# A change to a kernel

A Trainium2 kernel in Tile for eight cores. Each change is traced through the code before it is run; then its result is given, and at the end why.

## The inputs

From the reference program:

~~~python
kernel_name = 'mk_xattn_seq_d1_seqx_r4_edb9d5'
~~~

The reference program's inputs, by name, type and shape, before any split over the cores:

~~~text
x: bfloat16 [8, 256, 256]
ctx_1024: bfloat16 [8, 256, 256]
mask_BxSxS2_fk0: bfloat16 [8, 256, 256]
L0_xattn_Wq: bfloat16 [256, 256]
L0_xattn_bq: bfloat16 [256]
L0_xattn_Wk: bfloat16 [256, 256]
L0_xattn_bk: bfloat16 [256]
L0_xattn_Wv: bfloat16 [256, 256]
L0_xattn_bv: bfloat16 [256]
L0_xattn_Wo: bfloat16 [256, 256]
L0_xattn_bo: bfloat16 [256]
L0_xattn_Wg: bfloat16 [256, 256]
L0_xattn_bg: bfloat16 [256]
L0_xattn_W1: bfloat16 [1024, 256]
L0_xattn_b1: bfloat16 [1024]
L0_xattn_W2: bfloat16 [256, 1024]
L0_xattn_b2: bfloat16 [256]
L0_xattn_g1: bfloat16 [256]
L0_xattn_be1: bfloat16 [256]
L0_xattn_g2: bfloat16 [256]
L0_xattn_be2: bfloat16 [256]
~~~

## The kernel

This version passes the check below.

~~~python
from contextlib import ExitStack
import concourse.bass as bass
import concourse.tile as tile
from concourse import mybir
from concourse.masks import make_identity
from concourse.libnrt import CoreAddress, get_dma_mask_from_physical
from concourse.replica_groups import logical_to_physical_core_id
F32 = mybir.dt.float32
BF = mybir.dt.bfloat16
ACT = mybir.ActivationFunctionType
ALU = mybir.AluOpType
ENG = mybir.EngineType
PFX = "L0_xattn_"
GROUPS = [list(range(8))]
LOW, MIN_RC, MAX_RC = 1.0e-34, 1.0e-34, 1.0e33
SHIFT = -74.0
def mask_to_rank0(rank):
    return get_dma_mask_from_physical(logical_to_physical_core_id(rank, 0), logical_to_physical_core_id(0, 0))
def input_shard_spec():
    b = (("core_a", "core_b", "hbm"), None, None)
    return {"x": b, "ctx_1024": b, "mask_BxSxS2_fk0": b}
def kernel(tc, ins, outs):
    nc = tc.nc
    out = outs[0]
    W = {k: ins[PFX + k] for k in ("Wq", "bq", "Wk", "bk", "Wv", "bv", "Wo", "bo", "Wg", "bg", "W1", "b1", "W2", "b2", "g1", "be1", "g2", "be2")}
    with ExitStack() as st:
        cp = st.enter_context(tc.sbuf_pool(name="const", bufs=1))
        wk = st.enter_context(tc.sbuf_pool(name="work", bufs=2))
        pp = st.enter_context(tc.sbuf_pool(name="pexp", bufs=4))
        ps = st.enter_context(tc.psum_pool(name="ps", bufs=1))
        res = cp.tile([128, 2, 256], BF, name="res")
        with tc.manual_schedule(engines={ENG.Pool, ENG.PE, ENG.Activation, ENG.DVE}):
            last, good, redo = compute(nc, tc, ins, W, cp, wk, pp, ps, res)
        tc.hold_ready_signals(GROUPS, behind=last.ins)
        res2 = cp.tile([128, 2, 256], BF, name="res2")
        ok = nc.values_load(good[0:1, 0:1], min_val=0, max_val=1)
        with tc.If(ok < 1):
            redo(res2)
        fine = nc.values_load(good[0:1, 0:1], engines=(ENG.Pool, ENG.SP), min_val=0, max_val=1)
        with tc.If(fine < 1):
            nc.sync.dma_start(out=res[:], in_=res2[:])
        every = [cp.tile([128, 8, 256], BF, name=f"every{s}") for s in range(2)]
        n_inc = sum(bin(mask_to_rank0(r)).count("1") for r in range(1, 8))
        with tc.collective(replica_groups=GROUPS, shared_outs=[e[:] for e in every], sems=2) as cc:
            for arm in tc.SwitchCoreId([ENG.Pool, ENG.SP], n=512):
                rank = arm.logical % 8
                if rank == 0:
                    cc.wait_entry_barrier(synchronizes=[e[:] for e in every])
                    nc.sync.dma_start(out=out[0].rearrange("(s p) d -> p s d", p=128), in_=res[:])
                    for s in range(2):
                        cc.wait_inc(cc.sems[s], n_inc, acquire=[every[s][:]])
                        nc.sync.dma_start(out=out[1:8, s * 128:(s + 1) * 128, :].rearrange("b p d -> p b d"), in_=every[s][:, 1:8, :])
                else:
                    base = arm.logical - rank
                    tp = logical_to_physical_core_id(base, arm.node_id_4)
                    tgt = CoreAddress.from_physical(tp)
                    for s in range(2):
                        cc.remote_dma(every[s][:, rank, :], res[:, s, :], remote_sem=cc.sems[s], pid=tgt.pnc, routing_id=tgt.rid,
                                      dma_engine_mask=get_dma_mask_from_physical(arm.pa.phys, tp))
def compute(nc, tc, ins, W, cp, wk, pp, ps, res):
    V, A, P, T = nc.vector, nc.scalar, nc.gpsimd, nc.tensor
    mm = T.matmul
    x_sb = cp.tile([128, 2, 256], BF, name="x_sb")
    nc.sync.dma_start(out=x_sb[:, 0, :], in_=ins["x"][0, :128, :])
    A.dma_start(out=x_sb[:, 1, :], in_=ins["x"][0, 128:, :])
    m_sb = cp.tile([128, 2, 256], BF, name="m_sb")
    A.preload_act_table_set("natural_log_exp_and_others")
    A.dma_start(out=m_sb[:], in_=ins["mask_BxSxS2_fk0"][0].rearrange("(s p) t -> p s t", p=128))
    WT = {}
    for n, src, kk, oo in (("Wq", W["Wq"][:, :], 2, 256), ("Wk", W["Wk"][:, :], 2, 256), ("Wv", W["Wv"][:, :], 2, 256), ("Wo", W["Wo"][:, :], 2, 256),
                           ("ctx", ins["ctx_1024"][0], 2, 256), ("Wg", W["Wg"][:, :], 2, 256), ("W1", W["W1"][:, :], 2, 1024)):
        WT[n] = cp.tile([128, kk, oo], BF, name=n + "T")
        nc.sync.dma_start_transpose(out=WT[n][:], in_=src)
    count = [0]
    def bank(i, shape, dt, name):
        count[0] += 1
        return ps.tile(shape, dt, name=f"{name}_{count[0]}", offset=int(2048 * i))
    z = cp.tile([128, 128], BF, name="z")
    V.memset(z[:], 0.0)
    def keep_busy(*widths, b=0):
        wps = bank(b, [128, 4, 128], F32, "wps")
        for w in widths:
            mm(wps[:, :w, :], lhsT=z[:], rhs=z[:, None, :].to_broadcast([128, w, 128]), start=True, stop=True)
    keep_busy(4, 4, 4, 4, 4, 4, 2)
    iot = cp.tile([128, 8], mybir.dt.int32, name="iot")
    P.iota(iot[:], pattern=[[-16, 8]], base=0, channel_multiplier=1)
    par = [cp.tile([n, 128], BF, name=f"par{g}") for g, n in enumerate((4, 12, 128))]
    V.memset(par[2][:], 0.0)
    bt = cp.tile([128, 1792], BF, name="bt")
    V.memset(bt[:], 0.0)
    BO = {"bv": 0, "bo": 256, "b2": 512, "b1": 768}
    rows = {"g1": (0, 0), "be1": (0, 2), "bq": (2, 0), "g2": (1, 0), "be2": (1, 2), "b1": (1, 4)}
    def load_par(n):
        g, r = rows[n]
        P.dma_start(out=par[g][r:r + W[n].shape[0] // 128, :], in_=W[n][:].rearrange("(k p) -> k p", p=128))
    def load_bias(n):
        P.dma_start(out=bt[0:1, BO[n]:BO[n] + W[n].shape[0]], in_=W[n][:].rearrange("(o d) -> o d", o=1))
    for n in ("g1", "be1", "bq"):
        load_par(n)
    ident = cp.tile([128, 128], BF, name="ident")
    make_identity(nc, ident[:])
    va = cp.tile([128, 2, 16, 17], BF, name="va")
    low = cp.tile([128, 8, 17], BF, name="low")
    def pool_loads(names):
        for n in names:
            if n == "bg":
                P.dma_start(out=bt[1:2, 256:512], in_=W["bg"][:].rearrange("(o d) -> o d", o=1))
            elif n in rows:
                load_par(n)
            else:
                load_bias(n)
    def pool_constants():
        P.memset(va[:, :, :, 16:17], 1.0)
        P.memset(low[:], 0.0)
        P.memset(low[0:1, :, 16:17], LOW)
    pool_loads(("bv",))
    pm = cp.tile([128, 8], F32, name="pm")
    ge = cp.tile([128, 8], F32, name="ge")
    V.tensor_scalar(ge[:], iot[:], 0, None, op0=ALU.is_ge)
    V.tensor_scalar(pm[:], iot[:], 15, None, op0=ALU.is_le)
    V.tensor_tensor(pm[:], pm[:], ge[:], op=ALU.mult)
    par_eo = cp.tile([128, 2], F32, name="par_eo")
    V.tensor_reduce(par_eo[:], pm[:].rearrange("p (g e) -> p e g", e=2), axis=mybir.AxisListType.X, op=ALU.add)
    c_neg1e9 = cp.tile([128, 1], F32, name="c_neg1e9")
    V.memset(c_neg1e9[:], -1.0e9)
    c_eps = cp.tile([128, 1], F32, name="c_eps")
    V.memset(c_eps[:], 1e-5)
    ones = cp.tile([128, 128], BF, name="ones")
    V.memset(ones[:], 1.0)
    over = cp.tile([128, 1], BF, name="over")
    V.memset(over[:], -1.0 / 128)
    sel2 = cp.tile([128, 128], BF, name="sel2")
    def bias(ps, n):
        mm(ps, lhsT=sel2[:], rhs=bt[:, BO[n]:BO[n] + 256], start=True, stop=False)
    def biasT(ps, n, o, first):
        mm(ps, lhsT=bt[:, BO[n] + o:BO[n] + o + 128], rhs=sel2[:, :ps.shape[-1]], start=first, stop=False)
    mv = cp.tile([128, 2, 2], F32, name="mv1")
    st1 = cp.tile([128, 2, 6], F32, name="st1")
    rstd1 = cp.tile([128, 2, 1], F32, name="rstd1")
    def ln1_stats(s):
        V.bn_stats(st1[:, s, :], x_sb[:, s, :])
    def ln1_aggr(s):
        V.bn_aggr(mv[:, s, :], st1[:, s, :])
        A.activation(rstd1[:, s, :], mv[:, s, 1:2], ACT.Ln, bias=c_eps[:], scale=1.0)
    def ln1_exp(s):
        A.activation(rstd1[:, s, :], rstd1[:, s, :], ACT.Exp, scale=-0.5)
    mneg = cp.tile([128, 2, 256], BF, name="mneg")
    ln1_stats(0)
    V.tensor_scalar(sel2[:], iot[:, 0:1].to_broadcast([128, 128]), 1, None, op0=ALU.is_le)
    ln1_aggr(0)
    ln1_exp(0)
    ln1_stats(1)
    ln1_aggr(1)
    pool_loads(("bo", "bg", "g2", "be2", "b1"))
    for n in ("b1", "b2"):
        nc.sync.dma_start(out=bt[0:1, BO[n]:BO[n] + W[n].shape[0]], in_=W[n][:].rearrange("(o d) -> o d", o=1))
    WT["W2"] = cp.tile([128, 8, 256], BF, name="W2T")
    nc.sync.dma_start_transpose(out=WT["W2"][:], in_=W["W2"][:, :])
    pool_constants()
    wT = cp.tile([128, 2, 256], BF, name="wT")
    mq_ps = bank(4, [128, 516], BF, "mq_ps")
    mT_ps = mq_ps[:, 0:512].rearrange("p (q t s) -> p q t s", q=2, t=2)
    def turn_mask(q):
        for t in range(2):
            T.transpose(mT_ps[:, q, t, :], m_sb[:, q, t * 128:(t + 1) * 128], ident[:])
    prm = [cp.tile([128, n], F32, name=f"prm{g}") for g, n in enumerate((4, 12, 2))]
    pps = [None, None, None]
    def tr_prm(g):
        n = par[g].shape[0]
        if g == 2:
            pps[g] = bank(1, [128, 4], F32, "xs")[:]
            mm(pps[g][:, 2:4], lhsT=par[g][:], rhs=ident[:, 0:2], start=True, stop=True)
            return
        pps[g] = bank(5 - g, [128, n], BF, "pps")[:]
        T.transpose(pps[g], par[g][:], ident[:n, :n])
    def make_prm(g):
        if g == 0:
            A.activation(prm[g][:], pps[g], ACT.Identity)
        else:
            V.tensor_copy(prm[g][:], pps[g][:, 2:4] if g == 2 else pps[g])
    def col(n, i):
        g, r = rows[n]
        return prm[g][:, r + i:r + i + 1]
    tr_prm(0)
    keep_busy(3)
    make_prm(0)
    ln1_exp(1)
    seen = cp.tile([128, 4], F32, name="seen")
    A.activation(seen[:], prm[0][:], ACT.Identity)
    xh = cp.tile([128, 2, 256], BF, name="xh")
    psT = [[bank(6 - 4 * s + k, [128, 128], BF, "psT") for k in range(2)] for s in range(2)]
    xnT = cp.tile([128, 2, 256], BF, name="xnT")
    kT = cp.tile([128, 2, 256], BF, name="kT")
    qm = cp.tile([128, 2, 2, 256], BF, name="qm")
    def ln1(s):
        V.tensor_scalar(xh[:, s, :], x_sb[:, s, :], mv[:, s, 0:1], rstd1[:, s, :], op0=ALU.subtract, op1=ALU.mult)
    def ln1_turn(s):
        for k in range(2):
            T.transpose(psT[s][k][:], xh[:, s, k * 128:(k + 1) * 128], ident[:])
    def ln1_evac(s, k):
        if k == 0:
            A.activation(xnT[:, 0, s * 128:(s + 1) * 128], psT[s][0][:], ACT.Identity, bias=col("be1", 0), scale=col("g1", 0))
        else:
            V.tensor_scalar(xnT[:, 1, s * 128:(s + 1) * 128], psT[s][1][:], col("g1", 1), col("be1", 1), op0=ALU.mult, op1=ALU.add)
    def proj(o, n, m, ss=slice(0, 256)):
        for k in range(2):
            mm(o, lhsT=WT[n][:, k, m * 128:(m + 1) * 128], rhs=xnT[:, k, ss], start=(k == 0), stop=(k == 1))
    def proj_k(o, m, ss=slice(0, 256), start=True, stop=False):
        for k in range(2):
            mm(o, lhsT=WT["Wk"][:, k, m * 128:(m + 1) * 128], rhs=xnT[:, k, ss], start=start and k == 0, stop=stop and k == 1)
    def mean_off(o, m, start=False, stop=True):
        for k in range(2):
            mm(o, lhsT=WT["Wk"][:, k, m * 128:(m + 1) * 128], rhs=xm[:, k:k + 1].to_broadcast([128, o.shape[-1]]),
               start=start and k == 0, stop=stop and k == 1)
    xg = cp.tile([128, 2], F32, name="xg")
    xm = cp.tile([128, 2], BF, name="xm")
    ln1(0)
    ln1_turn(0)
    tr_prm(2)
    for k in range(2):
        mm(pps[2][:, k:k + 1], lhsT=xh[:, 0, k * 128:(k + 1) * 128], rhs=over[:], start=True, stop=True)
    turn_mask(0)
    ln1(1)
    ln1_turn(1)
    ln1_evac(0, 0)
    ln1_evac(0, 1)
    make_prm(2)
    V.tensor_tensor(xg[:], pps[2][:, 0:2], prm[0][:, 0:2], op=ALU.mult)
    V.tensor_tensor(xm[:], xg[:], prm[0][:, 2:4], op=ALU.subtract)
    ln1_evac(1, 0)
    ln1_evac(1, 1)
    q00 = bank(0, [128, 128], F32, "q")
    q1 = bank(7, [128, 256], F32, "q")
    k0 = [bank((5, 1)[t], [128, 128], F32, "k") for t in range(2)]
    kq = bank(6, [128, 384], F32, "kq")
    k1, q01 = kq[:, 0:256], kq[:, 256:384]
    proj(q00[:], "Wq", 0, slice(0, 128))
    def make_qm(m, q, s0, n):
        V.scalar_tensor_tensor(qm[:, m, :, s0:s0 + n], q[:, None, :].to_broadcast([128, 2, n]), col("bq", m),
                               par_eo[:, :, None].to_broadcast([128, 2, n]), op0=ALU.add, op1=ALU.mult)
    make_qm(0, q00[:], 0, 128)
    proj_k(k0[0][:], 0, slice(0, 128))
    mean_off(k0[0][:], 0)
    turn_mask(1)
    A.activation(kT[:, 0, 0:128], k0[0][:], ACT.Identity)
    A.activation(wT[:].rearrange("p t (q s) -> p q t s", q=2), mT_ps[:], ACT.Exp, bias=c_neg1e9[:], scale=1.0e9)
    proj_k(k0[1][:], 0, slice(128, 256))
    mean_off(k0[1][:], 0)
    proj(q1[:], "Wq", 1)
    vps = bank(7, [128, 2, 256], F32, "v_")
    def make_v(t):
        bias(vps[:, t, :], "bv")
        for k in range(2):
            mm(vps[:, t, :], lhsT=xnT[:, k, t * 128:(t + 1) * 128], rhs=WT["Wv"][:, k, :], start=False, stop=(k == 1))
    V.tensor_copy(kT[:, 0, 128:256], k0[1][:])
    make_qm(1, q1[:, 0:128], 0, 128)
    scs, pvs, pw = {}, {}, {}
    ON_PE = (3, 7)
    SPLIT = {7: (5, 7)}
    PAIR = (2, 4, 2, 5, 0, 2, 0)
    def scores(*pieces, ts=(0, 1)):
        for c, i in pieces:
            if 0 not in ts:
                continue
            scs.setdefault(c, [None, None])
            if c in SPLIT:
                scs[c][i] = bank(SPLIT[c][i], [128, 2, 2, 128], F32, "sc")[:]
            elif c == 0:
                if i == 0:
                    sc = [bank(2 - 2 * t, [128, 2, 512], F32, "sc") for t in range(2)]
                    scs[c] = [[sc[t][:, i, 0:256] for t in range(2)] for i in range(2)] + [sc]
            elif i == 0:
                sc = bank(PAIR[c], [128, 2, 2, 2, 128], F32, "sc")
                scs[c] = [sc[:, 0], sc[:, 1], sc]
        for t in ts:
            for c, i in pieces:
                s, m, r = c // 4, c % 4 // 2, 64 * (c % 2) + 32 * i
                mm(scs[c][i][t].rearrange("p (e s) -> p e s", e=2) if c == 0 else scs[c][i][:, t], lhsT=kT[r:r + 32, m, t * 128:(t + 1) * 128], rhs=qm[r:r + 32, m, :, s * 128:(s + 1) * 128],
                   start=c not in ON_PE or t == 0, stop=c not in ON_PE)
    def mask_on_pe(c, halves=(0, 1)):
        s = c // 4
        for i in halves:
            for t in range(2):
                mm(scs[c][i][:, t], lhsT=mneg[:, s, t * 128:(t + 1) * 128], rhs=ident[:, None, :].to_broadcast([128, 2, 128]),
                   start=False, stop=(t == 1))
    def fill(s, n):
        for _ in range(n):
            mm(X[s]["pr"][:], lhsT=z[:], rhs=x_sb[:, s, :], start=False, stop=False)
    def expo(c):
        pw[c] = pp.tile([128, 2, 4, 128], BF, name="p")
        if c == 0:
            for t in range(2):
                A.activation(pw[c][:, t].rearrange("p (i e) s -> p i (e s)", i=2), scs[c][2][t][:, :, 0:256], ACT.Exp, bias=SHIFT, scale=0.25)
        elif c in SPLIT:
            for i in range(2):
                A.activation(pw[c][:, :, 2 * i:2 * i + 2], scs[c][i], ACT.Exp, bias=SHIFT, scale=0.25)
        else:
            A.activation(pw[c][:].rearrange("p t (i e) s -> p i t (e s)", i=2), scs[c][2][:].rearrange("p i t e s -> p i t (e s)"),
                         ACT.Exp, bias=SHIFT, scale=0.25)
    masked = {}
    def mul(c, ts=slice(0, 2), eng=V, js=slice(0, 4)):
        if c not in masked:
            masked[c] = pp.tile([128, 2, 4, 128], BF, name="pw")
        w, s = masked[c], c // 4
        return eng.tensor_tensor(w[:, ts, js], pw[c][:, ts, js], wT[:, ts, None, s * 128:(s + 1) * 128].to_broadcast(
            [128, ts.stop - ts.start, js.stop - js.start, 128]), op=ALU.mult)
    def pv0(s, half):
        t = bank(((7, 6), (2, 0))[s][half], [128, 8, 17], F32, "pv")
        mm(t[:], lhsT=sel2[:], rhs=low[:], start=True, stop=False)
        pvs[s, half] = t[:]
    def pvm(c, js=range(4), ts=(0, 1), end=True):
        s, c4 = c // 4, c % 4
        p = masked.get(c, pw[c])
        for j in js:
            for t in ts:
                h = 4 * c4 + j
                last = end and j == 3 and t == 1 and c4 % 2 == 1
                mm(pvs[s, h // 8][:, h % 8, :], lhsT=p[:, t, j, :], rhs=va[:, t, h, :], start=False, stop=last)
    X = [{}, {}]
    def pre(s, half):
        ss = slice(s * 128, (s + 1) * 128)
        if half == 0:
            X[s]["pr"] = bank(4 - s, [128, 256], F32, "pr")
            bias(X[s]["pr"][:], "bo")
            mm(X[s]["pr"][:], lhsT=ident[:], rhs=x_sb[:, s, :], start=False, stop=False)
        else:
            for k in range(2):
                mm(X[s]["pr"][:], lhsT=WT["ctx"][:, k, ss], rhs=WT["Wg"][:, k, :], start=False, stop=False)
    def norm(s, halves=(0, 1), between=lambda: None):
        if 0 in halves:
            X[s]["o"] = wk.tile([128, 16, 16], BF, name="o")
            X[s]["rc"] = wk.tile([128, 16, 1], F32, name="rc")
        o, rc = X[s]["o"], X[s]["rc"]
        pieces = [(slice(8 * i, 8 * i + 8), pvs[s, i]) for i in halves]
        for hs, pv in pieces:
            V.reciprocal(rc[:, hs], pv[:, :, 16:17])
            between()
            V.tensor_tensor(o[:, hs], pv[:, :, 0:16], rc[:, hs].to_broadcast([128, hs.stop - hs.start, 16]), op=ALU.mult)
    def oT(s, ks=(0, 1)):
        if 0 in ks:
            X[s]["oT_ps"] = [None, None]
            X[s]["oT"] = wk.tile([128, 2, 128], BF, name="oT")
            if s == 0:
                X[s]["oT_both"] = bank(6, [128, 2, 128], BF, "oT_ps")
        of = X[s]["o"][:].rearrange("p h d -> p (h d)")
        for k in ks:
            X[s]["oT_ps"][k] = X[s]["oT_both"][:, k, :] if s == 0 else bank((2, 0)[k], [128, 128], BF, "oT_ps")[:]
            T.transpose(X[s]["oT_ps"][k], of[:, k * 128:(k + 1) * 128], ident[:])
    def oT_evac(s, ks=(0, 1)):
        if s == 0:
            V.tensor_copy(X[s]["oT"][:], X[s]["oT_both"][:])
            return
        for k in ks:
            if k == 0:
                A.activation(X[s]["oT"][:, k], X[s]["oT_ps"][k], ACT.Identity)
            else:
                V.tensor_copy(X[s]["oT"][:, k], X[s]["oT_ps"][k])
    def wo(s, ks=(0, 1)):
        for k in ks:
            mm(X[s]["pr"][:], lhsT=X[s]["oT"][:, k, :], rhs=WT["Wo"][:, k, :], start=False, stop=(k == 1))
    def stats(s):
        st6 = X[s]["st6"] = wk.tile([128, 6], F32, name="st6")
        V.bn_stats(st6[:], X[s]["pr"][:])
    def aggr(s):
        X[s]["mv"] = wk.tile([128, 2], F32, name="mv2")
        V.bn_aggr(X[s]["mv"][:], X[s]["st6"][:])
    def rstd(s):
        r = X[s]["rstd"] = wk.tile([128, 1], F32, name="rstd")
        A.activation(r[:], X[s]["mv"][:, 1:2], ACT.Ln, bias=c_eps[:], scale=1.0)
        A.activation(r[:], r[:], ACT.Exp, scale=-0.5)
    def center(s):
        t = X[s]["t2c"] = wk.tile([128, 256], BF, name="t2c")
        if s == 0:
            nm = wk.tile([128, 1], F32, name="nm")
            P.tensor_scalar(nm[:], X[s]["mv"][:, 0:1], -1.0, None, op0=ALU.mult)
            A.activation(t[:], X[s]["pr"][:], ACT.Identity, bias=nm[:], scale=1.0)
        else:
            for k in range(2):
                kc = slice(k * 128, (k + 1) * 128)
                V.tensor_scalar(t[:, kc], X[s]["pr"][:, kc], X[s]["mv"][:, 0:1], None, op0=ALU.subtract)
    def diag(s):
        d = X[s]["dg"] = wk.tile([128, 128], BF, name="dg")
        V.tensor_scalar(d[:], ident[:], X[s]["rstd"][:], None, op0=ALU.mult)
    def lT(s):
        X[s]["lT_ps"] = [None, None]
        for k in range(2):
            X[s]["lT_ps"][k] = bank((7, 5)[k], [128, 128], F32, "lT")[:]
            mm(X[s]["lT_ps"][k], lhsT=X[s]["t2c"][:, k * 128:(k + 1) * 128], rhs=X[s]["dg"][:], start=True, stop=True)
    def lT_evac(s):
        l = X[s]["lT"] = [wk.tile([128, 128], BF, name=f"lTs{k}") for k in range(2)]
        A.activation(l[0][:], X[s]["lT_ps"][0], ACT.Identity, bias=col("be2", 0), scale=col("g2", 0))
        V.tensor_scalar(l[1][:], X[s]["lT_ps"][1], col("g2", 1), col("be2", 1), op0=ALU.mult, op1=ALU.add)
    PIECES = [(b, range(2 * i, 2 * i + 2)) for i, b in enumerate((6, 1, 2, 0))], [(b, range(f, f + 1)) for f, b in enumerate((6, 1, 2, 0, 7, 5, 6, 1))]
    def hidden(s, i):
        if i == 0:
            X[s]["hp"], X[s]["hT"] = {}, {}
        b, fs = PIECES[s][i]
        X[s]["hp"][i] = bank(b, [128, len(fs), 128], F32, "hp")[:]
        X[s]["hT"][i] = wk.tile([128, len(fs), 128], BF, name=f"hT{s}_{i}")
    def ffn1_bias(s, i):
        hidden(s, i)
        for j, f in enumerate(PIECES[s][i][1]):
            biasT(X[s]["hp"][i][:, j, :], "b1", f * 128, j == 0)
    def ffn1(s, i, ks=(0, 1)):
        if s == 1:
            hidden(s, i)
        fs = PIECES[s][i][1]
        for j, f in enumerate(fs):
            for k in ks:
                mm(X[s]["hp"][i][:, j, :], lhsT=WT["W1"][:, k, f * 128:(f + 1) * 128], rhs=X[s]["lT"][k][:],
                   start=(s == 1 and k == 0), stop=(k == 1 and f == fs[-1]))
    def relu(s, i, on_act):
        h, t = X[s]["hp"][i], X[s]["hT"][i]
        b1 = col("b1", i)
        if s == 0 and on_act:
            A.activation(t[:], h, ACT.Relu)
        elif s == 0:
            V.tensor_scalar(t[:], h, 0.0, None, op0=ALU.max)
        elif on_act:
            A.activation(t[:, 0, :], h[:, 0, :], ACT.Relu, bias=b1, scale=1.0)
        else:
            V.tensor_scalar(t[:, 0, :], h[:, 0, :], b1, 0.0, op0=ALU.add, op1=ALU.max)
    def ffn2_bias(s):
        mm(X[s]["pr"][:], lhsT=sel2[:], rhs=bt[:, BO["b2"]:BO["b2"] + 256], start=False, stop=False, skip_group_check=True)
    def ffn2(s, i, last=False):
        for j, f in enumerate(PIECES[s][i][1]):
            mm(X[s]["pr"][:], lhsT=X[s]["hT"][i][:, j, :], rhs=WT["W2"][:, f, :], start=False,
               stop=(last and f == PIECES[s][i][1][-1]), skip_group_check=True)
    def final(s, res=res):
        A.activation(res[:, s, :], X[s]["pr"][:], ACT.Identity)
    off = cp.tile([128, 2, 16], BF, name="off")
    good = cp.tile([1, 1], mybir.dt.int32, name="good")
    def check(s):
        r = X[s]["rc"][:].rearrange("p h o -> p (h o)")
        c = wk.tile([128, 16], F32, name="clamped")
        P.tensor_scalar(c[:], r, MIN_RC, MAX_RC, op0=ALU.max, op1=ALU.min)
        return P.tensor_tensor(off[:, s, :], c[:], r, op=ALU.subtract)
    def verdict():
        n = bank(5, [128, 32], F32, "n")
        mm(n[:], lhsT=ones[:], rhs=off[:].rearrange("p s h -> p (s h)"), start=True, stop=True)
        tot = wk.tile([1, 1], F32, name="tot")
        def decide():
            V.tensor_reduce(tot[:], n[0:1, :], axis=mybir.AxisListType.X, op=ALU.add)
            P.tensor_scalar(good[:], tot[:], 0.0, None, op0=ALU.is_equal)
        return decide
    def redo(res2):
        bk = wk.tile([2, 128], BF, name="bk")
        nc.sync.dma_start(out=bk[:], in_=W["bk"][:].rearrange("(k p) -> k p", p=128))
        bps = bank(0, [128, 2], BF, "bps")
        T.transpose(bps[:], bk[:], ident[:2, :2])
        bkc = wk.tile([128, 2], F32, name="bkc")
        V.tensor_copy(bkc[:], bps[:])
        kf = wk.tile([128, 2, 256], BF, name="kf")
        for m in range(2):
            k_ = bank(1 + m, [128, 256], F32, "kf")
            for k in range(2):
                mm(k_[:], lhsT=WT["Wk"][:, k, m * 128:(m + 1) * 128], rhs=xnT[:, k, :], start=(k == 0), stop=(k == 1))
            V.tensor_scalar(kf[:, m, :], k_[:], bkc[:, m:m + 1], None, op0=ALU.add)
        for s in range(2):
            pv = bank(7, [128, 16, 17], F32, "pv")
            pvs[s, 0], pvs[s, 1] = pv[:, 0:8], pv[:, 8:16]
            for c in range(4):
                sc = bank(2 * (c % 2), [128, 4, 256], F32, "scx")
                for j in range(4):
                    h = 4 * c + j
                    mm(sc[:, j, :], lhsT=qm[h % 8 // 2 * 32:h % 8 // 2 * 32 + 32, h // 8, h % 2, s * 128:(s + 1) * 128],
                       rhs=kf[h % 8 // 2 * 32:h % 8 // 2 * 32 + 32, h // 8, :], start=(j % 2 == 0), stop=False)
                for j in range(4):
                    mm(sc[:, j, :], lhsT=ident[:], rhs=mneg[:, s, :], start=False, stop=(j % 2 == 1))
                nmax = wk.tile([128, 4], F32, name="nmax")
                V.tensor_reduce(nmax[:], sc[:], axis=mybir.AxisListType.X, op=ALU.max)
                V.tensor_scalar(nmax[:], nmax[:], -0.25, None, op0=ALU.mult)
                p = wk.tile([128, 4, 256], BF, name="pf")
                pT_ps = bank(4 + c % 2, [128, 2, 4, 128], BF, "pT")
                for j in range(4):
                    A.activation(p[:, j, :], sc[:, j, :], ACT.Exp, bias=nmax[:, j:j + 1], scale=0.25)
                    for t in range(2):
                        T.transpose(pT_ps[:, t, j, :], p[:, j, t * 128:(t + 1) * 128], ident[:])
                pw[0] = wk.tile([128, 2, 4, 128], BF, name="pTs")
                V.tensor_copy(pw[0][:], pT_ps[:])
                for j in range(4):
                    h = 4 * c + j
                    for t in range(2):
                        mm(pv[:, h, :], lhsT=pw[0][:, t, j, :], rhs=va[:, t, h, :], start=(h == 0 and t == 0), stop=(h == 15 and t == 1))
            rest(s, res2)
    def rest(s, res2):
        X[s] = {}
        norm(s)
        pre(s, 0)
        pre(s, 1)
        oT(s)
        oT_evac(s)
        wo(s)
        stats(s)
        aggr(s)
        rstd(s)
        center(s)
        diag(s)
        lT(s)
        lT_evac(s)
        for i in range(len(PIECES[s])):
            if s == 0:
                ffn1_bias(s, i)
            ffn1(s, i)
            relu(s, i, True)
        ffn2_bias(s)
        for i in range(len(PIECES[s])):
            ffn2(s, i, i == len(PIECES[s]) - 1)
        final(s, res2)
    T0, T1 = slice(0, 1), slice(1, 2)
    scores((0, 0), (0, 1), ts=(0,))
    proj_k(k1, 1)
    scores((0, 0), (0, 1), ts=(1,))
    scores((1, 0), (1, 1))
    expo(0)
    expo(1)
    mean_off(k1, 1)
    proj(q01, "Wq", 0, slice(128, 256))
    V.tensor_copy(kT[:, 1, :], k1)
    make_qm(0, q01, 128, 128)
    make_qm(1, q1[:, 128:256], 128, 128)
    make_v(0)
    make_v(1)
    scores((2, 0), (2, 1), (3, 0), (3, 1))
    expo(2)
    mul(0, T1, P)
    mul(0, T0)
    tr_prm(1)
    make_prm(1)
    V.tensor_scalar(mneg[:], m_sb[:], -1.0, 4.0e9, op0=ALU.add, op1=ALU.mult)
    V.tensor_copy(va[:, :, :, 0:16], vps[:].rearrange("p t (h d) -> p t h d", d=16))
    mask_on_pe(3)
    expo(3)
    pre(0, 0)
    mul(1)
    scores((4, 0), (4, 1))
    expo(4)
    pv0(0, 0)
    pvm(0)
    pvm(1)
    mul(2)
    norm(0, (0,))
    scores((5, 0), (5, 1))
    expo(5)
    pv0(0, 1)
    pvm(2)
    pvm(3)
    norm(0, (1,))
    pre(0, 1)
    mul(4, T1, P)
    mul(4, T0)
    scores((6, 0), (6, 1), (7, 0), (7, 1))
    expo(6)
    oT(0)
    oT_evac(0)
    mask_on_pe(7)
    expo(7)
    wo(0)
    mul(5)
    stats(0)
    mul(6, T1, P, slice(2, 4))
    mul(6, T0)
    aggr(0)
    mul(6, T1, V, slice(0, 2))
    pv0(1, 0)
    pvm(4)
    pre(1, 0)
    pvm(5)
    ffn1_bias(0, 0)
    pv0(1, 1)
    pvm(6, ts=(0,))
    pvm(7, (0, 1))
    pvm(6, ts=(1,))
    rstd(0)
    center(0)
    check(0)
    norm(1, (0,))
    pvm(7, (2, 3))
    pre(1, 1)
    oT(1, (0,))
    oT_evac(1, (0,))
    norm(1, (1,), between=lambda: diag(0))
    last = check(1)
    ffn1_bias(0, 1)
    lT(0)
    oT(1, (1,))
    oT_evac(1, (1,))
    lT_evac(0)
    ffn1_bias(0, 2)
    ffn2_bias(0)
    wo(1)
    ffn1(0, 0, (0,))
    ffn1(0, 1, (0,))
    decide = verdict()
    stats(1)
    aggr(1)
    decide()
    ffn1(0, 0, (1,))
    relu(0, 0, True)
    rstd(1)
    ffn1(0, 1, (1,))
    center(1)
    relu(0, 1, True)
    ffn1_bias(0, 3)
    ffn1(0, 2)
    diag(1)
    relu(0, 2, False)
    ffn1(0, 3)
    relu(0, 3, True)
    ffn2(0, 0)
    ffn2_bias(1)
    lT(1)
    lT_evac(1)
    ffn2(0, 1)
    ffn2(0, 3)
    ffn2(0, 2, True)
    final(0)
    for i in range(8):
        ffn1(1, i)
        relu(1, i, i % 2 == 1)
    for i in range(8):
        ffn2(1, i, i == 7)
    final(1)
    return last, good, redo
~~~

## The check

Each version is built for the chip and then run in the instruction-level simulator with its race detector on. The run must end, and the outputs must be finite and agree with the reference within bounds. A version can fail by a data race, a semaphore race, a deadlock, NaN or inf, wrong values, a read of memory that it has not written, or a refusal by the build. The simulator fills memory that was never written with NaN and refuses most reads of bytes that still belong to an earlier tile. Tile gives a tile its slot at its first write; tiles of one tag take their slots in the order in which the code first writes them, while other ready work may be reordered; a deadlock over slots is found when the kernel is built.

## Change 1, to the kernel above

~~~diff
--- before.py
+++ after.py
@@ -232,8 +232,7 @@
     q00 = bank(0, [128, 128], F32, "q")
     q1 = bank(7, [128, 256], F32, "q")
     k0 = [bank((5, 1)[t], [128, 128], F32, "k") for t in range(2)]
-    kq = bank(6, [128, 384], F32, "kq")
-    k1, q01 = kq[:, 0:256], kq[:, 256:384]
+    k1 = bank(6, [128, 256], F32, "k")[:]
     proj(q00[:], "Wq", 0, slice(0, 128))
     def make_qm(m, q, s0, n):
         V.scalar_tensor_tensor(qm[:, m, :, s0:s0 + n], q[:, None, :].to_broadcast([128, 2, n]), col("bq", m),
@@ -253,7 +252,8 @@
         for k in range(2):
             mm(vps[:, t, :], lhsT=xnT[:, k, t * 128:(t + 1) * 128], rhs=WT["Wv"][:, k, :], start=False, stop=(k == 1))
     V.tensor_copy(kT[:, 0, 128:256], k0[1][:])
-    make_qm(1, q1[:, 0:128], 0, 128)
+    make_qm(1, q1[:], 0, 256)
+    V.tensor_scalar(mneg[:], m_sb[:], -1.0, 4.0e9, op0=ALU.add, op1=ALU.mult)
     scs, pvs, pw = {}, {}, {}
     ON_PE = (3, 7)
     SPLIT = {7: (5, 7)}
@@ -515,24 +515,24 @@
     expo(0)
     expo(1)
     mean_off(k1, 1)
-    proj(q01, "Wq", 0, slice(128, 256))
     V.tensor_copy(kT[:, 1, :], k1)
-    make_qm(0, q01, 128, 128)
-    make_qm(1, q1[:, 128:256], 128, 128)
     make_v(0)
     make_v(1)
     scores((2, 0), (2, 1), (3, 0), (3, 1))
     expo(2)
     mul(0, T1, P)
     mul(0, T0)
+    q01 = bank(1, [128, 128], F32, "q")[:]
+    proj(q01, "Wq", 0, slice(128, 256))
+    make_qm(0, q01, 128, 128)
     tr_prm(1)
     make_prm(1)
-    V.tensor_scalar(mneg[:], m_sb[:], -1.0, 4.0e9, op0=ALU.add, op1=ALU.mult)
     V.tensor_copy(va[:, :, :, 0:16], vps[:].rearrange("p t (h d) -> p t h d", d=16))
     mask_on_pe(3)
     expo(3)
     pre(0, 0)
-    mul(1)
+    mul(1, T1, P)
+    mul(1, T0)
     scores((4, 0), (4, 1))
     expo(4)
     pv0(0, 0)
~~~

### Trace

1. Hunks, in order.
 - Hunk 1: `kq` (bank 6, 384 columns) goes. `k1` becomes its own [128,256] F32 tile in bank 6, and `q01` is no longer made here.
 - Hunk 2: one `make_qm(1, q1[:], 0, 256)` replaces a half, and the `mneg` op moves up on the Vector engine.
 - Hunk 3: the old `q01` projection and two `make_qm` calls go. `q01` is now a [128,128] F32 tile in bank 1, projected and used after `mul(0, T0)`. The old `mneg` line goes, and `mul(1)` is split into T1 on Pool and T0 on Vector.

2. `k1` in bank 6. `bank(6, [128, 256], F32, "k")[:]` is 1024 bytes, inside one 2 KiB bank. The prior tenant is `psT[0][0]` (6 - 0 + 0 = 6), last read by `ln1_evac(0, 0)`, which is earlier. `proj_k(k1, 1)` opens the group with start at k=0 and no stop; `mean_off(k1, 1)` adds with start=False and stops at k=1. Does another start hit bank 6 between them? The matmuls between are scores 0 (banks 2,3 and 0,1) and scores 1 (4096 bytes from bank 4, so banks 4,5). None touches bank 6, so the partial sum survives.

3. The next tenant of bank 6 is `scores` for c=3: PAIR[3]=5, 4096 bytes, banks 5,6. It must follow `V.tensor_copy(kT[:, 1, :], k1)`, which is emitted before it and is now the only reader of that tile.

4. `make_qm(1, q1[:], 0, 256)`. `q1` is [128,256] in bank 7. Input 0 is [128,2,256] by broadcast, `par_eo` broadcasts to [128,2,256], and the output is `qm[:, 1, :, 0:256]`: shapes agree. One tensor input is PSUM and the other SBUF, as the Trainium skill's PSUM page allows (at most one PSUM tensor input). `proj(q1[:], "Wq", 1)` is emitted before it, filling all 256 columns. `vps` takes bank 7 after this read, since `make_v(0)` comes later. The removed `make_qm(1, q1[:, 128:256], 128, 128)` leaves no column uncovered.

5. `mneg` moved. It reads `m_sb`, loaded by DMA and already read by `turn_mask(0)` and `turn_mask(1)`. Its tile is made before `ln1_stats(0)`. Its first reader is `mask_on_pe(3)`, later. No earlier access of `mneg` exists to conflict with.

6. `q01` in bank 1. Who holds bank 1? `pps[2]` "xs" first, then `k0[1]`, then the c=0 score tile for t=1: `bank(2 - 2 * t, [128, 2, 512], F32, "sc")` is 4096 bytes at offset 0, banks 0 and 1. Its i=1 half lies exactly in bank 1, where `q01` lands. Is it dead by then? Its only reader is `expo(0)`, emitted before the new projection, so the tile's release puts a wait on that activation before the first `proj(q01, ...)` matmul. The wait lies on PE and points back to ACT work that needs only scores 0, so no cycle arises.

7. After `q01`: `scores((4, 0), (4, 1))` uses PAIR[4]=0, banks 0,1. It comes after `make_qm(0, q01, 128, 128)`, the sole reader. It also reads `qm[r, 0, :, 128:256]`, just what that call writes; scores 5 read the same half. Scores 6 and 7 read m=1, columns 128 to 256, from step 4. Does any earlier score need them? c=0..3 use s=0, columns 0 to 128 only.

8. PE and Vector order around the move. PE: scores 2, scores 3, projection, `tr_prm(1)` (bank 4, free after `expo(1)`). Vector: `mul(0, T0)`, `make_qm(0, q01)`, `make_prm(1)`. Each waits only on work emitted earlier.

9. `mul(1, T1, P)` and `mul(1, T0)`. Operands are SBUF: `pw[1]`, `wT`, `masked[1]`; GpSimd need not touch PSUM. Together they cover t=1 and t=0 with js 0 to 4. Tag "pw" order stays 0,1,2,4,5,6 over four slots; c=5 reuses slot 0 after `pvm(0)`, emitted earlier. Tag "p": `expo(5)` reuses the slot of `pw[1]`, whose two readers precede it. `pvm(1)` reads both halves and follows both writes. Pool's next piece is `mul(4, T1, P)`, with no backward need.

10. Weighing. The riskiest new access is the `q01` write to bank 1 under the c=0 scores; `expo(0)` being emitted before it, as that tile's last reader, closes it. Values are computed from the same operands as before. No fault is found, so the version is forecast to pass.

Verdict before the run: it passes the check (chance of passing: 90 in 100).

### Result

The version passed the check.

## Why change 1 passed

A near version deadlocked:

~~~text
concourse.bass_interp.DeadlockException: Deadlock detected!
Tile sc_20_296 (needed by I-299, InstMatmult from kernel.py::279) is waiting for a slot of tag 'offset=10240 bytes=4096 bufs=1 align_bytes=32' of pool 'ps' (bufs=1); live tiles on the bytes of that tag's free slots: kq_14_244.
If tiles on the same bytes must be live at the same time, give one of them other bytes, for example with offset= or a larger ring window.
Core 0, ins I-300, InstMatmult from kernel.py::279 deadlocked waiting for instruction I-299, InstMatmult from kernel.py::279 to start in instruction I-300
[cut]
~~~

From that version to this one:

~~~diff
--- before.py
+++ after.py
@@ -233,6 +233,5 @@
     q1 = bank(7, [128, 256], F32, "q")
     k0 = [bank((5, 1)[t], [128, 128], F32, "k") for t in range(2)]
-    kq = bank(6, [128, 384], F32, "kq")
-    k1, q01 = kq[:, 0:256], kq[:, 256:384]
+    k1 = bank(6, [128, 256], F32, "k")[:]
     proj(q00[:], "Wq", 0, slice(0, 128))
     def make_qm(m, q, s0, n):
@@ -524,4 +523,5 @@
     mul(0, T1, P)
     mul(0, T0)
+    q01 = bank(1, [128, 128], F32, "q")[:]
     proj(q01, "Wq", 0, slice(128, 256))
     make_qm(0, q01, 128, 128)
~~~

The easiest break is the lifetime of the PSUM tile that holds bank 6. Scores for c=3 use `PAIR[3]` = 5: 4096 bytes at 5 * 2048 = 10240, which is banks 5 and 6. They get their slot only when bank 6's tile is dead.

In the near version `q01` was a slice of `kq`, whose projection and `make_qm(0, q01, 128, 128)` came after `scores((2, 0), (2, 1), (3, 0), (3, 1))`. The message says `sc_20_296`, 'offset=10240 bytes=4096', waits for a slot on whose bytes `kq_14_244` is live. The manually scheduled TensorE queue would have to pass those scores before it reached the projection that lets `kq` die. The rule comes from the message: a slot whose bytes hold a live tile is not given.

Here `k1 = bank(6, [128, 256], F32, "k")[:]` is a tile of its own, and its one reader, `V.tensor_copy(kT[:, 1, :], k1)`, stands before those scores. The kernel before the change also had `kq`, but it ran `make_qm(0, q01, 128, 128)` before them.

The new `q01 = bank(1, [128, 128], F32, "q")[:]` needs the c=0 score tile dead in banks 0 and 1. Its only reader, `expo(0)`, was issued earlier and waits on nothing later. The pass was in the simulator; a chip was not run.

The trace in hindsight. The forecast was right. Step 3 closed the place where the near version deadlocked: `k1` has a single reader, placed ahead of the c=3 scores. Step 6 closed the new home of `q01` in bank 1. Step 10 named bank 1 as the riskiest place, while the near run's message points at bank 6, but both were traced.

Step 2 is false in one detail: "the matmuls between are scores 0 (banks 2,3 and 0,1)". The t=0 call, in banks 2 and 3, stands before `proj_k(k1, 1)`; between it and `mean_off(k1, 1)` come only t=1 (banks 0 and 1) and c=1 (banks 4 and 5). Bank 6 stays untouched either way. The pass settles for the simulator the slot reuse of steps 3, 6 and 9.

To carry over. When a projection is moved later under a manual schedule, check that its PSUM tile's last reader still stands before the first write of the next tile on those bytes. A slice that shares a tile keeps the whole tile live until its own last read.
